# A change to a kernel

A Trainium2 kernel in raw Bass. Each change is traced through the code before it is run; then its result is given, and at the end why.

## The inputs

The reference program's inputs, by name, type and shape:

~~~text
x: float32 [1250, 1024]
src: int32 [20000]
dst: int32 [20000]
edge_type_8: int32 [20000]
L0_gnn_weight: float32 [8, 1024, 1024]
L0_gnn_root: float32 [1024, 1024]
L0_gnn_bias: float32 [1024]
L0_gnn_w_gate: float32 [2048, 1024]
L0_gnn_b_gate: float32 [1024]
L1_gnn_W: float32 [1024, 1024]
L1_gnn_b: float32 [1024]
~~~

## The kernel

This version passes the check below. Parts that the changes do not touch are left out, as marked.

~~~python
import concourse.bass as bass
from concourse import mybir
from contextlib import ExitStack
F32 = mybir.dt.float32
F32R = mybir.dt.float32r
# ... lines 6 to 12 stand in the diff
P = 128
N, D, R, E = 1250, 1024, 8, 20000
NT = (N + P - 1) // P
NPAD = NT * P
LAST = N - (NT - 1) * P
KT = D // P
# ... lines 19 to 26 stand in the diff
EPS = 1e-5
UNITS_Y = 2 * R
TILES_BODY = 2 * NT
# ... lines 30 to 42 stand in the diff
PLACE_TILE = 19
PLACE_TILES = 5
CHUNK = 16
CHUNKS = ECOL // CHUNK
SORT_TILES = PLACE_TILE + PLACE_TILES * CHUNKS
# ... lines 48 to 69 stand in the diff
    def link(self, ins):
        ins.then_inc(self.sem, 1)
        self.at = self.at + 1
        self.eng.wait_ge(self.sem, self.at)
def gnn_resnorm_kernel(nc, x, src, dst, edge_type, w_rel, w_root, b_root, w_gate, b_gate, w_gcn, b_gcn, out):
    def dram(name, shape, dt=F32):
        return nc.dram_tensor(name, shape, dt, kind="Internal").ap()
# ... lines 77 to 83 stand in the diff
    edge_d = dram("edge_rows", (2, E), F16)
    ctx = ExitStack()
    with ctx:
        KB = 1024
        base = (nc.sbuf_base + 63) // 64 * 64
# ... lines 89 to 94 left out
        def place(name, shape, dt, where, skip=0):
            return nc.alloc_sbuf_tensor_at(name, shape, dt, offset=at[where] + skip)
        def small(name, shape, dt):
            nonlocal base
            t = nc.alloc_sbuf_tensor_at(name, shape, dt, offset=base)
            size = mybir.dt.size(dt)
            for s in shape[1:]:
                size *= s
            base += (size + 31) // 32 * 32
            return t
# ... lines 105 to 108 left out
        WORK = place("WORK", [P, 7 * D], F32, "work")
        SPHI = place("SPHI", [P, 2 * D], F32R, "split_hi")
        SPLO = place("SPLO", [P, 2 * D], F32R, "split_lo")
        STAGE = place("STAGE", [P, 2, HW], F32, "stage")
        ONEHOT = place("ONEHOT", [P, SLOTS, P], F32R, "onehot")
# ... lines 114 to 125 left out
        BIAS_GCN = place("BIAS_GCN", [P, D], F32, "xt_hi", 4 * NPAD * 4)
# ... lines 127 to 132 left out
        sp_hi = SPHI[:, :].rearrange("p (r n) -> p r n", r=SLOTS)
# ... lines 134 to 142 stand in the diff
        XIN = WORK[:, 5 * D:7 * D].rearrange("p (r n) -> p r n", r=2)
        ROOT = WORK[:, 6 * D:7 * D]
# ... lines 145 to 160 left out
        DSTHOT = place("DSTHOT", [P, HOTS, NCOL], BF16, "split_hi")
        SRCHOT = place("SRCHOT", [P, HOTS, P], BF16, "raw_w", KB)
        TALLY = place("TALLY", [P, 2, NCOL], I32, "split_hi", HOTS * NCOL * 2)
        WORTH = place("WORTH", [P, ETILES], F32, "raw_w")
# ... lines 165 to 174 left out
        def field(name, shape, dt):
            nonlocal fields_at
            t = place(name, shape, dt, "work", fields_at)
            size = mybir.dt.size(dt)
            for s in shape[1:]:
                size *= s
            fields_at += (size + 31) // 32 * 32
            return t
# ... lines 183 to 188 left out
        CARRY = field("CARRY", [P, CHUNKS, NT], F32)
# ... lines 190 to 201 left out
        FIRST = field("FIRST", [EPART, CHUNK], F32)
        SHARE = field("SHARE", [EPART, CHUNK], F32)
# ... lines 204 to 210 stand in the diff
        RREC = place("RREC", [P, 2, RING, 4], I32, "records", 16 * ETILES)
        IOTA = small("IOTA", [P, P], F16)
# ... lines 213 to 224 stand in the diff
        DEG_MAX = small("DEG_MAX", [P, 1], F32)
        LARGE = small("LARGE", [1, 1], I32)
        STATS = small("STATS", [P, 2, 6], F32)
        MV = small("MV", [P, 2], F32)
        VAR = small("VAR", [P, 1], F32)
# ... lines 230 to 236 stand in the diff
            return ctx.enter_context(nc.semaphore(name))
# ... lines 238 to 254 left out
        rows_total = sem("rows_total")
        offsets = sem("offsets")
        pos_ready = sem("pos_ready")
# ... lines 258 to 269 left out
        hot_ready = sem("hot_ready")
        src_fields = sem("src_fields")
        src_hot_ready = sem("src_hot_ready")
        cells_done = sem("cells_done")
# ... lines 274 to 276 left out
        cells_taken = sem("cells_taken")
        cells_added = sem("cells_added")
# ... lines 279 to 292 stand in the diff
        u0_turned = sem("u0_turned")
# ... lines 294 to 301 left out
        u_in = sem("u_in")
# ... lines 303 to 345 left out
        def u_parts(t):
            cols = slice(HW, D) if t == 1 else slice(0, HW)
# ... lines 348 to 374 left out
        def after(eng, s, value):
            if not (isinstance(value, int) and value <= 0):
                eng.wait_ge(s, value)
        @block.sync
        def _(sp):
# ... lines 380 to 417 left out
            def load_root(t):
                sp.dma_start(ROOT.rearrange("p (h n) -> p h n", h=2), root_d[bass.ds(t * P, P), :, :]).then_inc(u_in, 16)
            def load_u(t):
                after(sp, u_ready, t)
                sp.dma_start(SUMS, agg_d[bass.ds(t * P, P), :]).then_inc(u_in, 16)
# ... lines 423 to 429 stand in the diff
                if t == 2:
# ... lines 431 to 434 left out
                for rows, part in ((GATE[t % 2].rearrange("p (h n) -> p h n", h=2), gate_d), (gate_upper_of(t), upper_d)):
                    sp.dma_start(rows, part[bass.ds(t * P, P), :, :]).then_inc(gate_in[t % 2], 16)
# ... lines 437 to 457 left out
                load_gate_slice(1, t)
# ... lines 459 to 467 stand in the diff
            load_gate(0)
# ... lines 469 to 479 left out
            def load_c(d, b):
                after(sp, c_split, d - 1)
                sp.dma_start(CIN[b][:, :], count_d[:, bass.ds(d * NPAD, NPAD)]).then_inc(c_in[b], 16)
# ... lines 483 to 505 left out
        def _(pool):
# ... lines 507 to 509 left out
            nc.gpsimd.affine_select(out=IDENT[:, :], in_=IDENT[:, :], compare_op=ALU.not_equal, fill=1.0, base=0,
                                    pattern=[[-1, P]], channel_multiplier=1).then_inc(consts, 1)
            nc.gpsimd.iota(IOTA[:, :], pattern=[[1, P]], base=0, channel_multiplier=0,
                           allow_small_or_imprecise_dtypes=True).then_inc(consts, 1)
            nc.gpsimd.iota(LANE[:, :], pattern=[[0, 1]], base=0, channel_multiplier=1,
                           allow_small_or_imprecise_dtypes=True).then_inc(consts, 1)
# ... lines 516 to 522 stand in the diff
            nc.gpsimd.memset(PADREC[:, :, 2:3].bitcast(F32), -1.0).then_inc(pad_set, 1)
# ... lines 524 to 548 left out
            for i in range(turns):
                pool.wait_ge(pos_ready, i + 1)
# ... lines 551 to 556 left out
            pool.dma_start(REC[:, :, :].rearrange("p t f -> p (t f)"),
                           rec_d.rearrange("(p t) f -> p (t f)", p=P)).then_inc(sorted_in, 16)
# ... lines 559 to 594 stand in the diff
# ... lines 595 to 624 left out
        def _(pe):
# ... lines 626 to 637 left out
            def gemm(i, jt, b, first_unit=False):
# ... lines 639 to 647 left out
                for k in range(4 * b, 4 * b + 4):
                    if first_unit and t == 0:
                        pe.wait_ge(w_split, k + 1)
                    for n, (lhs, rhs) in enumerate(((xhi, whi), (xhi, wlo), (xlo, whi))):
                        last = pe.matmul(PG[:, bank, :], lhs[:, k, t * P:(t + 1) * P], rhs[:, j % 2, k, :],
# ... lines 653 to 675 stand in the diff
# ... lines 676 to 714 left out
            def turn_u0(t):
# ... lines 716 to 719 left out
                slot = row_slot(rows_hi, t)
# ... lines 721 to 738 left out
            def half_tile(s):
# ... lines 740 to 744 left out
                t, h = divmod(s - STEPS_GEMM, 2)
# ... lines 746 to 757 stand in the diff
# ... lines 758 to 761 left out
            for q in range(2, SORT_TILES):
                for b in range(2):
                    gemm(q // TILES_BODY, q % TILES_BODY, b, first_unit=q < NT)
# ... lines 765 to 776 stand in the diff
                for k in range(KT // 2):
                    last = pe.transpose(PM[:, 0, k * P:(k + 1) * P], USUM[:, HW + k * P:HW + (k + 1) * P], IDENT[:, :])
# ... lines 779 to 908 left out
        def _(act):
# ... lines 910 to 916 left out
            def w_high(k, high, raw):
                nc.scalar.activation(high[:, k, :], raw[:, k, :], ACT.Copy).then_inc(w_hi, 1)
            def evac(i, jt):
# ... lines 920 to 923 left out
                nc.scalar.activation(STAGE[:, b, :], PG[:, jt % 4, :], ACT.Copy).then_inc(evac_done, 1)
            def store_y(i, jt):
# ... lines 926 to 928 left out
                act.dma_start(y_d[bass.ds(q * P, P), :], STAGE[:, b, :]).then_inc(y_out[b], 16)
            def w_high_next(i, jt):
                j, k = jt // NT, jt % NT - 1
                b = (j + 1) % 2
# ... lines 933 to 957 stand in the diff
            def take_upper(n):
                act.wait_ge(upper_done, n + 1)
                act.wait_ge(y_out[n % 2], 16 * ((UNITS_Y + 4) * NT // 2 + n // 2))
                nc.scalar.activation(STAGE[:, n % 2, :], PG[:, upper_bank(n), :], ACT.Copy).then_inc(upper_taken, 1)
            def store_upper(n):
                row = ((UNITS_Y + 4 + n % 2) * NT + n // 2) * P
                act.wait_ge(upper_taken, n + 1)
                act.dma_start(y_d[row:row + P, :], STAGE[:, n % 2, :]).then_inc(y_out[n % 2], 16)
            def tile_end(s):
# ... lines 967 to 971 left out
# ... lines 972 to 990 stand in the diff
# ... lines 991 to 993 left out
            for jt in range(TILES_BODY - 1):
                evac(0, jt)
                store_y(0, jt)
# ... lines 997 to 1006 stand in the diff
# ... lines 1007 to 1009 left out
                    nc.scalar.activation(gcn_hi[:, k, cols], gcn_raw_of(h, slice(k, k + 1))[:, 0, :], ACT.Copy).then_inc(gcn_high_done, 1)
            def u_high(t):
# ... lines 1012 to 1014 left out
                nc.scalar.activation(u_parts(t)[0], PM[:, 0, :], ACT.Copy).then_inc(u_hi, 1)
# ... lines 1016 to 1091 left out
        def _(dve):
# ... lines 1093 to 1135 left out
            def key_hots(c, b):
                cols = slice(c * CHUNK, (c + 1) * CHUNK)
# ... lines 1138 to 1141 left out
            def hot_chunk(c):
# ... lines 1143 to 1146 left out
                cols = slice(c * CHUNK, (c + 1) * CHUNK)
# ... lines 1148 to 1150 left out
            def take_histogram(c):
# ... lines 1152 to 1154 left out
                V.tensor_copy(BEFORE[0][:, c, :, :], PM[:, 2, 0:CHUNK * NT].rearrange("p (e g) -> p e g", e=CHUNK)).then_inc(hist_taken, 1)
            def degrees():
                take_histogram(CHUNKS - 1)
# ... lines 1158 to 1166 stand in the diff
                link(V.tensor_tensor(COUNT_16[:, 0, :], COUNT_I[:, 0, :], COUNT_I[:, 1, :], ALU.subtract))
# ... lines 1168 to 1175 left out
            def group_starts():
# ... lines 1177 to 1179 left out
                link(V.tensor_copy(T10[:, 1, :], T10I[:, :]))
                link(V.memset(T10[:, 2, 0:1], 0.0))
# ... lines 1182 to 1196 stand in the diff
                                     CARRY[:, c, :].unsqueeze(1).to_broadcast([P, CHUNK - 1, NT]), ALU.add))
                link(V.tensor_scalar(START_LOW[:, :, :], START_I[:, :, :], SPLIT - 1, None, ALU.bitwise_and))
# ... lines 1199 to 1203 left out
                V.tensor_scalar(LANEHOT[:, :, 0:EPART], EDGE_ROWS[:, 0, :].rearrange("p (e q) -> p e q", e=CHUNK), LANE[:, 0:1], None,
                                ALU.is_equal).then_inc(lanes_ready, 1)
            def ranks_a(c):
                cols = slice(c * CHUNK, (c + 1) * CHUNK)
# ... lines 1208 to 1214 left out
            def shares(c):
# ... lines 1216 to 1223 left out
                link(V.tensor_reduce(SHARE[:, :], KEY_PART[:, :, :], AXIS_X, ALU.add))
            def positions(c):
# ... lines 1226 to 1236 stand in the diff
                elif q == 1:
# ... lines 1238 to 1255 left out
                elif q >= PLACE_TILE:
                    c, part = divmod(q - PLACE_TILE, PLACE_TILES)
# ... lines 1258 to 1264 stand in the diff
                        ranks_b(c)
                    elif part == 3:
                        shares(c)
                    else:
# ... lines 1269 to 1276 stand in the diff
                V.tensor_reduce(DEG_MAX[:, :], DEG[:, :], AXIS_X, ALU.max).then_inc(deg_max_ready, 1)
# ... lines 1278 to 1283 left out
                V.tensor_scalar(t_half, t_dst, 1, None, ALU.arith_shift_right)
# ... lines 1285 to 1348 stand in the diff
                V.tensor_tensor(rows, rows, row_slot(rows_lo, t), ALU.add).then_inc(u0_summed, 1)
            def u0_low(t):
                dve.wait_ge(u0_hi, t + 1)
                V.tensor_tensor(turned_slot(xlo, t), PG[:, 0, :].rearrange("p (k n) -> p k n", n=P),
                                turned_slot(xhi, t).bitcast(F32), ALU.subtract).then_inc(u0_split, 1)
            def upper_gate_work(s):
                t, odd = divmod(s - (STEPS_GEMM - 7), 2)
                if 0 <= t < NT and not odd:
                    u0_sum(t)
# ... lines 1358 to 1374 stand in the diff
                    x_low(1)
# ... lines 1376 to 1381 left out
            def start_sums(run):
                dve.wait_ge(bias_in, run * 16 + 16)
                V.tensor_copy(U[:, 1:NT, :], U[:, 0:1, :].to_broadcast([P, NT - 1, HW])).then_inc(work_clear, 1)
                dve.wait_ge(work_clear, run + 1)
# ... lines 1386 to 1393 stand in the diff
            for row in raw[:4]:
                last = V.memset(row, 0.0)
            last.then_inc(rows_free, 1)
# ... lines 1397 to 1411 stand in the diff
                if t == 0:
# ... lines 1413 to 1416 left out
                V.tensor_tensor(USUM[:, HW:D], U[:, t, :], ROOT[:, HW:D], ALU.add).then_inc(u_ready, 1)
            def gcn_low(k):
# ... lines 1419 to 1421 left out
                V.tensor_tensor(gcn_lo[:, k, 0:HW], gcn_raw_of(0, slice(k, k + 1))[:, 0, :], gcn_hi[:, k, 0:HW].bitcast(F32),
                                ALU.subtract).then_inc(gcn_split[0], 1)
# ... lines 1424 to 1534 left out
            def counts_high(d, b):
# ... lines 1536 to 1540 left out
                V.tensor_copy(counts_of(d, b)[0], CIN[b][:, :]).then_inc(c_high, 1)
            def counts_low(d, b):
                dve.wait_ge(c_high, d + 1)
                high, low = counts_of(d, b)
                V.tensor_tensor(low, CIN[b][:, :], high.bitcast(F32), ALU.subtract).then_inc(c_split, 1)
# ... lines 1546 to 1548 left out
            def finish(d, b):
# ... lines 1550 to 1552 left out
                    return
# ... lines 1554 to 1560 stand in the diff
                dve.wait_ge(res_in[b], (d - b) * 8 + 16)
                link(V.scalar_tensor_tensor(y, y, 0.0, res[b], ALU.max, ALU.add))
                norm(y, out_ready, d + NT)
            def finish_halves(d, b):
                y = result[b]
                after(dve, out_done[b], (d - b) * 8)
                dve.wait_ge(res_in[b], (d - b) * 8 + 16)
# ... lines 1568 to 1574 stand in the diff
                link(last)
# ... lines 1576 to 1612 left out
~~~

## The check

Each version is built for the chip and then run in the instruction-level simulator with its race detector on. The run must end, and the outputs must be finite and agree with the reference within bounds. A version can fail by a data race, a semaphore race, a deadlock, NaN or inf, wrong values, a read of memory that it has not written, or a refusal by the build. The simulator fills memory that was never written with NaN and refuses most reads of bytes that still belong to an earlier tile.

## Change 1, to the kernel above

~~~diff
--- before.py
+++ after.py
@@ -6,7 +6,7 @@
 F16 = mybir.dt.float16
 BF16 = mybir.dt.bfloat16
 I32 = mybir.dt.int32
-I16 = mybir.dt.int16
+U16 = mybir.dt.uint16
 ALU = mybir.AluOpType
 ACT = mybir.ActivationFunctionType
 AXIS_X = mybir.AxisListType.X
@@ -19,8 +19,9 @@
 HW = 512
 EPART, ECOL = 125, E // 125
 EROWS = ECOL // 2
-NPAIR = (E // 2 + N // 2 + NT * (P - 1)) // P
-ETILES = 2 * NPAIR
+PER = 3
+NTRI = ((E + (PER - 1) * N) // PER + NT * (P - 1)) // P
+ETILES = PER * NTRI
 NKEY = NT * R
 FAR = 1 << 20
 RING = 8
@@ -30,13 +31,14 @@
 SUBSTEPS = 2 * TILES_BODY
 YROWS = R * NPAD
 NCOL = NPAD // 2
-HIGH_CELL = 1 << 16
+HIGH_CELL = 1 << 15
+ROUND = float(3 << 22)
 SPLIT = 1024
 EXACT = 256
-AHEAD = 2
-HOTS = 8
+HOTS = 2 * PER
 EARLY = 5
 SLOTS = 4
+RAWS = 8
 EDGE_TILE = 3
 HIST_TILE = 4
 PREFIX_TILE = 16
@@ -48,22 +50,21 @@
 SETUP_STEP = 148
 COUNT_FROM, COUNT_TO = 150, 216
 RUN0_FROM, RUN0_TO = 229, 315
-RUN1_FROM, RUN1_TO = 324, 413
+RUN1_FROM, RUN1_TO = 325, 413
 TURN0_STEP = 417
 SUMS0_STEP, ROWS1_STEP = 219, 321
 LEAD = 2
 STEPS_GEMM = SUBSTEPS * (UNITS_Y + 4) // 2
 STEPS_ALL = STEPS_GEMM + 2 * NT
-def spread(start, end, count=NPAIR):
+def spread(start, end, count=NTRI):
     steps = end - start
     bounds = [k * count // steps for k in range(steps + 1)]
     return {start + k: range(bounds[k], bounds[k + 1]) for k in range(steps)}
-COUNT_GROUPS = NPAIR // 2
-COUNT_PAIRS = {s: range(2 * these.start, 2 * these.stop) for s, these in spread(COUNT_FROM, COUNT_TO, COUNT_GROUPS).items()}
-RUN0_PAIRS = spread(RUN0_FROM, RUN0_TO)
-RUN1_PAIRS = spread(RUN1_FROM, RUN1_TO)
-def ahead(pairs):
-    return {s - LEAD: these for s, these in pairs.items()}
+COUNT_TRIS = spread(COUNT_FROM, COUNT_TO)
+RUN0_TRIS = spread(RUN0_FROM, RUN0_TO)
+RUN1_TRIS = spread(RUN1_FROM, RUN1_TO)
+def ahead(tris):
+    return {s - LEAD: these for s, these in tris.items()}
 class Chain:
     def __init__(self, eng, sem):
         self.eng, self.sem, self.at = eng, sem, 0
@@ -77,7 +78,7 @@
     y_d = dram("y", ((UNITS_Y + 6) * NPAD, HW))
     agg_d = dram("agg", (NPAD, HW))
     x1_d = dram("x1", (NPAD, D))
-    count_d = dram("edge_count", (P, NT * NPAD), I16)
+    count_d = dram("edge_count", (P, NT * NPAD), U16)
     hhi_d = dram("h_hi", (KT * P, D))
     hlo_d = dram("h_lo", (KT * P, D))
     rec_d = dram("records", (P * ETILES, 4), I32)
@@ -134,9 +135,9 @@
         sp_lo = SPLO[:, :].rearrange("p (r n) -> p r n", r=SLOTS)
         HST_HI = place("HST_HI", [P, D], F32R, "stage")
         HST_LO = place("HST_LO", [P, D], F32R, "xt_hi", (UT + D) * 4)
-        CIN = [place("CIN0", [P, NPAD], I16, "raw_w"), place("CIN1", [P, NPAD], I16, "stage")]
+        CIN = [place("CIN0", [P, NPAD], U16, "raw_w"), place("CIN1", [P, NPAD], U16, "stage")]
         U = WORK[:, 0:NT * HW].rearrange("p (g n) -> p g n", g=NT)
-        COUNT = WORK[:, 0:NT * NPAD // 2].bitcast(I16).rearrange("p (g n) -> p g n", g=NT)
+        COUNT = WORK[:, 0:NT * NPAD // 2].bitcast(U16).rearrange("p (g n) -> p g n", g=NT)
         RAW2 = place("RAW2", [P, 2, HW], F32, "raw_w")
         RAW3 = place("RAW3", [P, 2, HW], F32, "early")
         raw = [WORK[:, 5 * D + r * HW:5 * D + (r + 1) * HW] for r in range(4)] + [RAW2[:, 0, :], RAW2[:, 1, :], RAW3[:, 0, :], RAW3[:, 1, :]]
@@ -204,7 +205,8 @@
         O_POS = field("O_POS", [EPART, CHUNK], I32)
         O_LANE = field("O_LANE", [EPART, CHUNK], I32)
         O_TILE = field("O_TILE", [EPART, CHUNK], I32)
-        O_HALF = field("O_HALF", [EPART, CHUNK], I32)
+        O_THIRD = field("O_THIRD", [EPART, CHUNK], F32)
+        O_ROW = field("O_ROW", [EPART, CHUNK], F32)
         assert fields_at <= at["raw_w"] - at["work"] + 4 * KB
         KEY = place("KEY", [EPART, ECOL], F32, "onehot")
         REC = place("REC", [P, ETILES, 4], I32, "records")
@@ -213,12 +215,15 @@
         IDX = small("IDX", [P, 2, RING], I32)
         LANE = small("LANE", [P, 1], F32)
         IDENT = small("IDENT", [P, P], F32)
-        GROUP = small("GROUP", [1, NPAIR], I32)
+        GROUP = small("GROUP", [1, NTRI], I32)
         DINV = small("DINV", [P, NT], F32)
+        DINV_OUT = small("DINV_OUT", [P, NT], F32)
+        LANE_I = small("LANE_I", [P, 1], I32)
+        CELL_WORTH = small("CELL_WORTH", [P, 2], F32)
         SRC_LOC = place("SRC_LOC", [P, ETILES], F32, "early")
-        CELL = place("CELL", [P, ETILES], F32, "early", 4 * ETILES)
-        ADDR = place("ADDR", [EPART, ECOL], I32, "early", 8 * ETILES)
-        COLS = place("COLS", [P, NCOL], F16, "early", 8 * ETILES + 4 * ECOL)
+        CELL = place("CELL", [P, ETILES], F32, "early", 832)
+        ADDR = place("ADDR", [EPART, ECOL], I32, "early", 1664)
+        COLS = place("COLS", [P, NCOL], F16, "early", 1664 + 4 * ECOL)
         T10 = place("T10", [P, 4, NT], F32, "onehot", 768)
         T10I = place("T10I", [P, NT], I32, "onehot", 928)
         DEG = place("DEG", [P, NT], F32, "onehot", 1792)
@@ -230,7 +235,7 @@
         RSTD = small("RSTD", [P, 1], F32)
         MINUS_HALF = small("MINUS_HALF", [P, NT], F32)
         assert base <= nc.sbuf_usable_end, (base, nc.sbuf_usable_end)
-        PAIRSUM = place("PAIRSUM", [1, 2, NPAIR], F32, "onehot", 1024)
+        TRISUM = place("TRISUM", [1, 2, NTRI], F32, "onehot", 1024)
         PG = ctx.enter_context(nc.psum_tensor("PG", [P, 4, HW], F32))
         PM = ctx.enter_context(nc.psum_tensor("PM", [P, 4, HW], F32))
         def sem(name):
@@ -279,14 +284,14 @@
         count_out = sem("count_out")
         work_clear = sem("work_clear")
         rows_free = sem("rows_free")
-        got = [sem(f"got{b}") for b in range(2 * SLOTS)]
+        got = [sem(f"got{b}") for b in range(RAWS)]
         row_scaled = sem("row_scaled")
-        pair_summed = sem("pair_summed")
+        row_added = sem("row_added")
         msg_hi = sem("msg_hi")
         msg_split = sem("msg_split")
-        pair_ready = sem("pair_ready")
-        pair_done = sem("pair_done")
-        pair_added = sem("pair_added")
+        tri_ready = sem("tri_ready")
+        tri_done = sem("tri_done")
+        tri_added = sem("tri_added")
         agg_out = sem("agg_out")
         u0_in = [sem(f"u0_in{b}") for b in range(4)]
         u0_summed = sem("u0_summed")
@@ -423,7 +428,7 @@
                 load_root(t)
             def load_gate(t):
                 if t == 0:
-                    sp.wait_ge(pair_done, 2 * NPAIR)
+                    sp.wait_ge(tri_done, 2 * NTRI)
                 if t == 1:
                     sp.wait_ge(u_ready, 2)
                     sp.wait_ge(u0_turned, NT)
@@ -459,9 +464,9 @@
             for t in range(NT // 2, KT):
                 sp.wait_ge(upper_done, 2 * (t - 2))
                 load_gate_slice(1, t)
-            sp.wait_ge(msg_split, 2 * NPAIR - 2)
+            sp.wait_ge(msg_split, 2 * NTRI - 2)
             load_root(0)
-            sp.wait_ge(msg_split, 2 * NPAIR - 1)
+            sp.wait_ge(msg_split, 2 * NTRI - 1)
             sp.dma_start(USUM[:, 0:HW], agg_d[0:P, :]).then_inc(sums0_in, 16)
             sp.wait_ge(u0_summed, NT)
             sp.dma_start(BIAS_GATE[:, :], b_gate.partition_broadcast(P)).then_inc(bias_gate_in, 16)
@@ -516,7 +521,7 @@
             nc.gpsimd.iota(COLS[:, :], pattern=[[1, NCOL]], base=0, channel_multiplier=0,
                            allow_small_or_imprecise_dtypes=True).then_inc(consts, 1)
             nc.gpsimd.memset(MINUS_HALF[:, :], -0.5).then_inc(consts, 1)
-            nc.gpsimd.iota(PAIRSUM[:, 1, :], pattern=[[P, NPAIR]], base=0, channel_multiplier=0,
+            nc.gpsimd.iota(TRISUM[:, 1, :], pattern=[[P, NTRI]], base=0, channel_multiplier=0,
                            allow_small_or_imprecise_dtypes=True).then_inc(consts, 1)
             nc.gpsimd.memset(PADREC[:, :, 0:1], FAR).then_inc(pad_set, 1)
             nc.gpsimd.memset(PADREC[:, :, 1:2], 0).then_inc(pad_set, 1)
@@ -559,36 +564,42 @@
             pool.wait_ge(sorted_in, 16)
             pool.wait_ge(deg_ready, 1)
             nc.gpsimd.tensor_tensor(DINV[:, :], DEG[:, :], MINUS_HALF[:, :], ALU.pow).then_inc(dinv_ready, 1)
-            def src_hot(pair):
-                after(pool, cells_done, pair + AHEAD + 1 - HOTS // 2)
-                for e in range(2):
-                    tile = 2 * pair + e
+            def src_hot(tri):
+                after(pool, cells_done, tri - 1)
+                for e in range(PER):
+                    tile = PER * tri + e
                     last = nc.gpsimd.tensor_scalar(SRCHOT[:, tile % HOTS, :], IOTA[:, 0:P], SRC_LOC[:, tile:tile + 1], None,
                                                    ALU.is_equal)
                 last.then_inc(src_hot_ready, 1)
             pool.wait_ge(src_fields, 1)
-            for pair in range(NPAIR):
-                src_hot(pair)
-            pool.wait_ge(cells_added, NPAIR + AHEAD)
+            for tri in range(NTRI):
+                src_hot(tri)
+            pool.wait_ge(cells_added, NTRI)
             pool.dma_start(count_d, COUNT.rearrange("p g n -> p (g n)")).then_inc(count_out, 16)
             def bias_into_sums(run):
                 pool.dma_start(U[:, 0, :], b_root[run * HW:(run + 1) * HW].partition_broadcast(P)).then_inc(bias_in, 16)
             pool.wait_ge(count_out, 16)
             bias_into_sums(0)
+            def row_free(row):
+                tri, e = divmod(row, PER)
+                if e == PER - 1:
+                    after(pool, msg_split, tri + 1)
+                else:
+                    after(pool, row_added, (PER - 1) * tri + e + 1)
             for run in range(2):
                 for b in range(2):
                     pool.wait_ge(y_out[b], 16 * R * NT // 2 * (run + 1))
                 pool.wait_ge(rows_free, run + 1)
                 for tile in range(ETILES):
-                    pair = tile // 2 + run * NPAIR
-                    after(pool, msg_split if tile % 2 else pair_summed, pair - (SLOTS - 1))
+                    row_free(run * ETILES + tile - RAWS)
                     pool.sem_inc(passed_pool, 1)
+                    slot = (run * ETILES + tile) % RAWS
                     pool.indirect_dma_start(
-                        out=raw[tile % (2 * SLOTS)], out_offset=None, in_=y_d[0:(run + 1) * YROWS, :],
+                        out=raw[slot], out_offset=None, in_=y_d[0:(run + 1) * YROWS, :],
                         in_offset=bass.IndirectOffsetOnAxis(ap=REC[:, tile, 0:1], axis=0),
-                        bounds_check=(run + 1) * YROWS - 1, oob_is_err=False).then_inc(got[tile % (2 * SLOTS)], 16)
+                        bounds_check=(run + 1) * YROWS - 1, oob_is_err=False).then_inc(got[slot], 16)
                 if run == 0:
-                    pool.wait_ge(pair_added, NPAIR)
+                    pool.wait_ge(tri_added, NTRI)
                     pool.dma_start(agg_d[0:NPAD, :].rearrange("(g p) n -> p g n", p=P), U).then_inc(agg_out, 16)
                     pool.wait_ge(agg_out, 16)
                     bias_into_sums(1)
@@ -653,23 +664,24 @@
                                          start=(k == 0 and n == 0), stop=(k == KT - 1 and n == 2))
                 if b == 1:
                     last.then_inc(gemm_done, 1)
-            def count_pair(pair, n):
-                pe.wait_ge(hot_ready, pair + 1)
-                pe.wait_ge(src_hot_ready, pair + 1)
-                pe.wait_ge(cells_taken, pair + (AHEAD - 1))
-                for e in range(2):
+            def count_tri(tri):
+                pe.wait_ge(hot_ready, tri + 1)
+                pe.wait_ge(src_hot_ready, tri + 1)
+                after(pe, cells_taken, tri - 1)
+                for e in range(PER):
+                    slot = (PER * tri + e) % HOTS
                     for h in range(2):
-                        last = pe.matmul(PM[:, 2 * (n % 2) + h, 0:NCOL // 2], SRCHOT[:, (2 * n + e) % HOTS, :],
-                                         DSTHOT[:, (2 * n + e) % HOTS, h * (NCOL // 2):(h + 1) * (NCOL // 2)],
-                                         start=(e == 0), stop=(e == 1))
+                        last = pe.matmul(PM[:, 2 * (tri % 2) + h, 0:NCOL // 2], SRCHOT[:, slot, :],
+                                         DSTHOT[:, slot, h * (NCOL // 2):(h + 1) * (NCOL // 2)],
+                                         start=(e == 0), stop=(e == PER - 1))
                 last.then_inc(cells_done, 1)
-            def message_pair(pair, slot, run):
-                pair = pair + run * NPAIR
-                pe.wait_ge(pair_ready, pair + 1)
-                pe.wait_ge(msg_split, pair + 1)
-                after(pe, pair_added, pair + 1 - SLOTS)
+            def message_tri(tri, run):
+                slot, tri = tri % SLOTS, tri + run * NTRI
+                pe.wait_ge(tri_ready, tri + 1)
+                pe.wait_ge(msg_split, tri + 1)
+                after(pe, tri_added, tri + 1 - SLOTS)
                 pe.matmul(PM[:, slot, :], ONEHOT[:, slot, :], sp_hi[:, slot, :], start=True, stop=False)
-                pe.matmul(PM[:, slot, :], ONEHOT[:, slot, :], sp_lo[:, slot, :], start=False, stop=True).then_inc(pair_done, 1)
+                pe.matmul(PM[:, slot, :], ONEHOT[:, slot, :], sp_lo[:, slot, :], start=False, stop=True).then_inc(tri_done, 1)
             def turn_edges():
                 pe.wait_ge(edge_cast, 1)
                 pe.wait_ge(x_split, 2 * 4)
@@ -746,12 +758,11 @@
                 if h == 0 and t + 1 < NT:
                     turn_u0(t + 1)
                 gate_upper(t, h)
-            def steps(start, end, pairs={}, pair_step=None):
+            def steps(start, end, tris={}, tri_step=None):
                 for s in range(start, end):
                     half_tile(s)
-                    for pair in pairs.get(s, ()):
-                        pair_step(pair, pair)
-            pe.sem_inc(cells_done, AHEAD)
+                    for tri in tris.get(s, ()):
+                        tri_step(tri)
             turn_x(0)
             turn_x(1)
             for b in range(2):
@@ -765,12 +776,12 @@
                 if q + 2 < NT:
                     turn_x(q + 2)
                 sort_matmuls(q)
-            steps(2 * SORT_TILES, RUN0_FROM, COUNT_PAIRS, count_pair)
+            steps(2 * SORT_TILES, RUN0_FROM, COUNT_TRIS, count_tri)
             pe.wait_ge(deg_max_ready, 1)
-            pe.wait_ge(cells_taken, NPAIR + AHEAD)
+            pe.wait_ge(cells_taken, NTRI)
             pe.transpose(PM[:, 3, 0:P], DEG_MAX[:, 0:1].to_broadcast([P, P]), IDENT[:, :]).then_inc(deg_max_turned, 1)
-            steps(RUN0_FROM, RUN1_FROM, RUN0_PAIRS, lambda pair, n: message_pair(pair, n % SLOTS, 0))
-            steps(RUN1_FROM, TURN0_STEP, RUN1_PAIRS, lambda pair, n: message_pair(pair, n % SLOTS, 1))
+            steps(RUN0_FROM, RUN1_FROM, RUN0_TRIS, lambda tri: message_tri(tri, 0))
+            steps(RUN1_FROM, TURN0_STEP, RUN1_TRIS, lambda tri: message_tri(tri, 1))
             def turn_u(t):
                 pe.wait_ge(u_ready, t + 1)
                 after(pe, u_split, t)
@@ -933,25 +944,27 @@
                 if 0 <= k < KT:
                     act.wait_ge(w_in[b][k], 16 * (i + j + 1))
                     w_high(k, whi[:, b, :, :], wraw[:, b, :, :])
-            def scale_row(pair, slot, run):
-                act.wait_ge(got[2 * slot], 16 * (run * NPAIR // SLOTS + pair // SLOTS + 1))
-                nc.scalar.activation(raw[2 * slot], raw[2 * slot], ACT.Copy,
-                                     scale=REC[:, 2 * pair, 1:2].bitcast(F32)).then_inc(row_scaled, 1)
-            def msg_high(pair, slot, run):
-                act.wait_ge(pair_summed, run * NPAIR + pair + 1)
-                after(act, pair_done, run * NPAIR + pair + 1 - SLOTS)
-                nc.scalar.activation(sp_hi[:, slot, :], raw[2 * slot + 1], ACT.Copy).then_inc(msg_hi, 1)
-            def message(pair, run):
-                if pair == 0:
-                    scale_row(0, 0, run)
-                if pair + 1 < NPAIR:
-                    scale_row(pair + 1, (pair + 1) % SLOTS, run)
-                msg_high(pair, pair % SLOTS, run)
-            def take_counts(pair, n):
-                act.wait_ge(cells_done, pair + (1 + AHEAD))
-                act.wait_ge(cells_added, pair + (AHEAD - 1))
-                nc.scalar.activation(TALLY[:, n % 2, :].rearrange("p (h n) -> p h n", h=2),
-                                     PM[:, 2 * (n % 2):2 * (n % 2) + 2, 0:NCOL // 2], ACT.Copy).then_inc(cells_taken, 1)
+            def scale_row(tri, run):
+                row = run * ETILES + PER * tri
+                act.wait_ge(got[row % RAWS], 16 * (row // RAWS + 1))
+                nc.scalar.activation(raw[row % RAWS], raw[row % RAWS], ACT.Copy,
+                                     scale=REC[:, PER * tri, 1:2].bitcast(F32)).then_inc(row_scaled, 1)
+            def msg_high(tri, run):
+                n, row = run * NTRI + tri, run * ETILES + PER * tri + PER - 1
+                act.wait_ge(row_added, (PER - 1) * (n + 1))
+                after(act, tri_done, n + 1 - SLOTS)
+                nc.scalar.activation(sp_hi[:, tri % SLOTS, :], raw[row % RAWS], ACT.Copy).then_inc(msg_hi, 1)
+            def message(tri, run):
+                if tri == 0:
+                    scale_row(0, run)
+                if tri + 1 < NTRI:
+                    scale_row(tri + 1, run)
+                msg_high(tri, run)
+            def take_counts(tri):
+                act.wait_ge(cells_done, tri + 1)
+                after(act, cells_added, tri - 1)
+                nc.scalar.activation(TALLY[:, tri % 2, :].rearrange("p (h n) -> p h n", h=2),
+                                     PM[:, 2 * (tri % 2):2 * (tri % 2) + 2, 0:NCOL // 2], ACT.Copy, scale=2.0).then_inc(cells_taken, 1)
             def u0_high(t):
                 act.wait_ge(u0_turned, t + 1)
                 nc.scalar.activation(turned_slot(xhi, t), PG[:, 0, :].rearrange("p (k n) -> p k n", n=P), ACT.Copy).then_inc(u0_hi, 1)
@@ -972,19 +985,18 @@
                 w_high_next(i, jt)
                 if s <= STEPS_GEMM:
                     store_y(i, jt)
-            def steps(start, end, pairs={}, run=None):
+            def steps(start, end, tris={}, run=None):
                 for s in range(start, end):
                     if s % 2 == 0:
                         tile_end(s)
                     if s > STEPS_GEMM:
                         take_upper(s - STEPS_GEMM - 1)
                         store_upper(s - STEPS_GEMM - 1)
-                    for pair in pairs.get(s, ()):
+                    for tri in tris.get(s, ()):
                         if run is None:
-                            take_counts(pair, pair)
+                            take_counts(tri)
                         else:
-                            message(pair, run)
-            act.sem_inc(cells_taken, AHEAD)
+                            message(tri, run)
             x_high(0)
             for k in range(KT):
                 if k == 2:
@@ -997,10 +1009,10 @@
                 if jt + 2 < NT:
                     x_high(jt + 2)
                 w_high_next(0, jt)
-            steps(SUBSTEPS, RUN0_FROM - LEAD, COUNT_PAIRS)
+            steps(SUBSTEPS, RUN0_FROM - LEAD, COUNT_TRIS)
             act.wait_ge(sorted_in, 16)
-            steps(RUN0_FROM - LEAD, RUN1_FROM - LEAD, ahead(RUN0_PAIRS), 0)
-            steps(RUN1_FROM - LEAD, TURN0_STEP, ahead(RUN1_PAIRS), 1)
+            steps(RUN0_FROM - LEAD, RUN1_FROM - LEAD, ahead(RUN0_TRIS), 0)
+            steps(RUN1_FROM - LEAD, TURN0_STEP, ahead(RUN1_TRIS), 1)
             def gcn_high(h, ks):
                 cols = slice(h * HW, (h + 1) * HW)
                 for k in ks:
@@ -1158,9 +1170,8 @@
                 link(V.tensor_reduce(DEG[:, :], PM[:, 3, 0:NKEY].rearrange("p (g r) -> p g r", g=NT), AXIS_X, ALU.add))
                 V.tensor_scalar(DEG[:, :], DEG[:, :], 1.0, None, ALU.add).then_inc(deg_ready, 1)
                 dve.wait_ge(deg_ready, 1)
-                link(V.tensor_copy(T10I[:, :], DEG[:, :]))
-                link(V.tensor_scalar(T10I[:, :], T10I[:, :], 1, None, ALU.logical_shift_right))
-                V.tensor_copy(T10[:, 0, :], T10I[:, :]).then_inc(rows_total, 1)
+                link(V.tensor_scalar(T10[:, 0, :], DEG[:, :], 1.0 / PER, None, ALU.mult))
+                V.tensor_scalar(T10[:, 0, :], T10[:, 0, :], ROUND, ROUND, ALU.add, ALU.subtract).then_inc(rows_total, 1)
                 link(V.tensor_copy(COUNT_I[:, 0, :], PM[:, 3, 0:NKEY]))
                 link(V.tensor_scalar(COUNT_I[:, 1, :], COUNT_I[:, 0, :], SPLIT - 1, None, ALU.bitwise_and))
                 V.tensor_copy(COUNT_16[:, 1, :], COUNT_I[:, 1, :])
@@ -1182,15 +1193,15 @@
                 for g in range(1, NT):
                     link(V.tensor_tensor(T10[:, 2, g:g + 1], T10[:, 2, g - 1:g], T10[:, 1, g - 1:g], ALU.add))
                 link(V.tensor_tensor(T10[:, 3, :], PM[:, 0, 0:NT], T10[:, 2, :], ALU.add))
-                link(V.scalar_tensor_tensor(CARRY[:, :, :], T10[:, 3, :].unsqueeze(1).to_broadcast([P, CHUNKS, NT]), 2.0,
+                link(V.scalar_tensor_tensor(CARRY[:, :, :], T10[:, 3, :].unsqueeze(1).to_broadcast([P, CHUNKS, NT]), float(PER),
                                             CARRY[:, :, :], ALU.mult, ALU.add))
-            def pair_groups():
+            def tri_groups():
                 dve.wait_ge(consts, 6)
-                link(V.memset(PAIRSUM[:, 0, :], 0.0))
+                link(V.memset(TRISUM[:, 0, :], 0.0))
                 for g in range(1, NT):
-                    link(V.scalar_tensor_tensor(PAIRSUM[:, 0, :], PAIRSUM[:, 1, :], T10[0:1, 2, g:g + 1], PAIRSUM[:, 0, :],
+                    link(V.scalar_tensor_tensor(TRISUM[:, 0, :], TRISUM[:, 1, :], T10[0:1, 2, g:g + 1], TRISUM[:, 0, :],
                                                 ALU.is_ge, ALU.add))
-                link(V.tensor_copy(GROUP[:, :], PAIRSUM[:, 0, :]))
+                link(V.tensor_copy(GROUP[:, :], TRISUM[:, 0, :]))
             def chunk_starts(c):
                 V.tensor_copy(START_I[:, 0, :], CARRY[:, c, :])
                 link(V.tensor_tensor(START_I[:, 1:CHUNK, :], BEFORE[0][:, c, 0:CHUNK - 1, :],
@@ -1226,11 +1237,14 @@
                 cols = slice(c * CHUNK, (c + 1) * CHUNK)
                 V.reciprocal(REC[0:EPART, cols, 1].bitcast(F32), SHARE[:, :])
                 link(V.tensor_tensor(O_POS[:, :], FIRST[:, :], RANK[:, :], ALU.add))
-                V.tensor_scalar(O_LANE[:, :], O_POS[:, :], 1, P - 1, ALU.logical_shift_right, ALU.bitwise_and)
-                V.tensor_scalar(O_HALF[:, :], O_POS[:, :], 1, None, ALU.bitwise_and)
-                link(V.tensor_scalar(O_TILE[:, :], O_POS[:, :], 8, 1, ALU.logical_shift_right, ALU.logical_shift_left))
-                link(V.tensor_tensor(O_TILE[:, :], O_TILE[:, :], O_HALF[:, :], ALU.add))
-                V.scalar_tensor_tensor(ADDR[:, cols], O_LANE[:, :], float(ETILES), O_TILE[:, :], ALU.mult, ALU.add).then_inc(pos_ready, 1)
+                link(V.tensor_scalar(O_THIRD[:, :], O_POS[:, :], 1.0, 1.0 / PER, ALU.subtract, ALU.mult))
+                link(V.tensor_scalar(O_ROW[:, :], O_THIRD[:, :], ROUND, ROUND, ALU.add, ALU.subtract))
+                V.tensor_copy(O_LANE[:, :], O_ROW[:, :])
+                link(V.scalar_tensor_tensor(O_THIRD[:, :], O_ROW[:, :], -float(PER), O_POS[:, :], ALU.mult, ALU.add))
+                V.tensor_scalar(O_TILE[:, :], O_LANE[:, :], 7, None, ALU.logical_shift_right)
+                link(V.tensor_scalar(O_LANE[:, :], O_LANE[:, :], P - 1, None, ALU.bitwise_and))
+                link(V.scalar_tensor_tensor(O_THIRD[:, :], O_TILE[:, :], float(PER), O_THIRD[:, :], ALU.mult, ALU.add))
+                V.scalar_tensor_tensor(ADDR[:, cols], O_LANE[:, :], float(ETILES), O_THIRD[:, :], ALU.mult, ALU.add).then_inc(pos_ready, 1)
             def sort_step(q):
                 if q == 0:
                     edge_rows()
@@ -1258,7 +1272,7 @@
                     if part == 0:
                         chunk_starts(c)
                         if c == 0:
-                            pair_groups()
+                            tri_groups()
                     elif part == 1:
                         ranks_a(c)
                     elif part == 2:
@@ -1269,8 +1283,12 @@
                         positions(c)
             def clear_counts():
                 link(V.memset(WORK[:, 0:NT * NPAD // 2].bitcast(I32), 0))
+                link(V.tensor_copy(LANE_I[:, :], LANE[:, :]))
+                link(V.tensor_scalar(LANE_I[:, :], LANE_I[:, :], 1, None, ALU.bitwise_and))
+                V.tensor_scalar(CELL_WORTH[:, 0:1], LANE_I[:, :], -1.0, 2.0, ALU.mult, ALU.add)
+                link(V.tensor_scalar(CELL_WORTH[:, 1:2], LANE_I[:, :], 0.5, 0.5, ALU.mult, ALU.add))
                 for g in range(NT):
-                    last = V.tensor_copy(COUNT[:, g, g * P:(g + 1) * P], IDENT[:, :])
+                    last = V.tensor_scalar(COUNT[:, g, g * P:(g + 1) * P], IDENT[:, :], CELL_WORTH[:, 0:1], None, ALU.mult)
                 link(last)
             def count_setup():
                 dve.wait_ge(deg_ready, 1)
@@ -1285,64 +1303,65 @@
                 link(V.tensor_scalar(t_odd, t_dst, 1, None, ALU.bitwise_and))
                 V.tensor_scalar(WORTH[:, :], t_odd, float(HIGH_CELL - 1), 1.0, ALU.mult, ALU.add)
                 link(V.scalar_tensor_tensor(CELL[:, :], t_grp, float(P // 2), t_half, ALU.mult, ALU.add))
-            def count_hot(pair, n):
-                after(dve, cells_done, pair + AHEAD + 1 - HOTS // 2)
-                for e in range(2):
-                    s = (2 * n + e) % HOTS
-                    tile = bass.ds(pair * 2 + e, 1)
-                    last = V.tensor_scalar(DSTHOT[:, s, :], COLS[:, :], CELL[:, tile], WORTH[:, tile], ALU.is_equal, ALU.mult)
+            def count_hot(tri):
+                after(dve, cells_done, tri - 1)
+                for e in range(PER):
+                    tile = PER * tri + e
+                    last = V.tensor_scalar(DSTHOT[:, tile % HOTS, :], COLS[:, :], CELL[:, tile:tile + 1], WORTH[:, tile:tile + 1],
+                                           ALU.is_equal, ALU.mult)
                 last.then_inc(hot_ready, 1)
-            def group_of(pair):
-                return dve.value_load(GROUP[0:1, bass.ds(pair, 1)], min_val=0, max_val=NT - 1)
-            def count_add(pair, n):
-                g = group_of(pair)
-                dve.wait_ge(cells_taken, pair + 1 + AHEAD)
+            def group_of(tri):
+                return dve.value_load(GROUP[0:1, tri:tri + 1], min_val=0, max_val=NT - 1)
+            def count_add(tri):
+                g = group_of(tri)
+                dve.wait_ge(cells_taken, tri + 1)
                 acc = COUNT[:, bass.ds(g, 1), :].rearrange("p a n -> p (a n)")
-                V.tensor_tensor(acc, acc, TALLY[:, n % 2, :].bitcast(I16), ALU.add).then_inc(cells_added, 1)
-                dve.wait_ge(cells_added, pair + 1 + AHEAD)
-            def msg_sum(pair, slot, run):
-                dve.wait_ge(got[2 * slot + 1], 16 * (run * NPAIR // SLOTS + pair // SLOTS + 1))
-                dve.wait_ge(row_scaled, run * NPAIR + pair + 1)
-                V.scalar_tensor_tensor(raw[2 * slot + 1], raw[2 * slot + 1], REC[:, 2 * pair + 1, 1:2].bitcast(F32),
-                                       raw[2 * slot], ALU.mult, ALU.add).then_inc(pair_summed, 1)
-                V.tensor_scalar(ONEHOT[:, slot, :], IOTA[:, 0:P], REC[:, 2 * pair, 2:3].bitcast(F32), None,
-                                ALU.is_equal).then_inc(pair_ready, 1)
-            def msg_low(pair, slot, run):
-                dve.wait_ge(msg_hi, run * NPAIR + pair + 1)
-                V.tensor_tensor(sp_lo[:, slot, :], raw[2 * slot + 1], sp_hi[:, slot, :].bitcast(F32),
+                V.tensor_tensor(acc, acc, TALLY[:, tri % 2, :].bitcast(U16), ALU.add).then_inc(cells_added, 1)
+                dve.wait_ge(cells_added, tri + 1)
+            def count_step(tri):
+                if tri > 0:
+                    count_add(tri - 1)
+                if tri + 1 < NTRI:
+                    count_hot(tri + 1)
+                else:
+                    count_add(tri)
+            def add_row(tri, e, run):
+                row, n = run * ETILES + PER * tri + e, run * NTRI + tri
+                this = raw[row % RAWS]
+                dve.wait_ge(got[row % RAWS], 16 * (row // RAWS + 1))
+                if e == 1:
+                    dve.wait_ge(row_scaled, n + 1)
+                else:
+                    dve.wait_ge(row_added, (PER - 1) * n + e - 1)
+                V.scalar_tensor_tensor(this, this, REC[:, PER * tri + e, 1:2].bitcast(F32), raw[(row - 1) % RAWS], ALU.mult,
+                                       ALU.add).then_inc(row_added, 1)
+            def msg_hot(tri):
+                V.tensor_scalar(ONEHOT[:, tri % SLOTS, :], IOTA[:, 0:P], REC[:, PER * tri, 2:3].bitcast(F32), None,
+                                ALU.is_equal).then_inc(tri_ready, 1)
+            def msg_low(tri, run):
+                row, slot = run * ETILES + PER * tri + PER - 1, tri % SLOTS
+                dve.wait_ge(msg_hi, run * NTRI + tri + 1)
+                V.tensor_tensor(sp_lo[:, slot, :], raw[row % RAWS], sp_hi[:, slot, :].bitcast(F32),
                                 ALU.subtract).then_inc(msg_split, 1)
-            def msg_add(pair, n, run):
-                g = group_of(pair)
-                dve.wait_ge(pair_done, pair + (run * NPAIR + 1))
+            def msg_add(tri, run):
+                g = group_of(tri)
+                dve.wait_ge(tri_done, tri + (run * NTRI + 1))
                 acc = U[:, bass.ds(g, 1), :].rearrange("p a n -> p (a n)")
-                V.tensor_tensor(acc, acc, PM[:, n % SLOTS, :], ALU.add).then_inc(pair_added, 1)
-                dve.wait_ge(pair_added, pair + (run * NPAIR + 1))
-            def count_hots(group):
-                for pair in (2 * group, 2 * group + 1):
-                    count_hot(pair, pair)
-            def count_adds(group):
-                for pair in (2 * group, 2 * group + 1):
-                    count_add(pair, pair)
-            def count_step(pair):
-                group, odd = divmod(pair, 2)
-                if odd:
-                    return
-                if group > 0:
-                    count_adds(group - 1)
-                if group + 1 < COUNT_GROUPS:
-                    count_hots(group + 1)
-                else:
-                    count_adds(group)
-            def message_step(pair, run):
-                if run == 1 and pair == 0:
+                V.tensor_tensor(acc, acc, PM[:, tri % SLOTS, :], ALU.add).then_inc(tri_added, 1)
+                dve.wait_ge(tri_added, tri + (run * NTRI + 1))
+            def message_step(tri, run):
+                if run == 1 and tri == 0:
                     start_sums(1)
-                msg_sum(pair, pair % SLOTS, run)
-                if pair >= SLOTS - 1:
-                    msg_add(pair - (SLOTS - 1), pair - (SLOTS - 1), run)
-                msg_low(pair, pair % SLOTS, run)
+                add_row(tri, 1, run)
+                msg_hot(tri)
+                for e in range(2, PER):
+                    add_row(tri, e, run)
+                if tri >= SLOTS - 1:
+                    msg_add(tri - (SLOTS - 1), run)
+                msg_low(tri, run)
             def last_adds(run):
-                for pair in range(NPAIR - (SLOTS - 1), NPAIR):
-                    msg_add(pair, pair, run)
+                for tri in range(NTRI - (SLOTS - 1), NTRI):
+                    msg_add(tri, run)
             def u0_sum(t):
                 dve.wait_ge(u0_in[t % 4], 32 * (t // 4 + 1))
                 rows = row_slot(rows_hi, t)
@@ -1358,17 +1377,16 @@
                 t, odd = divmod(s - (STEPS_GEMM - 2), 2)
                 if 0 <= t < NT and not odd:
                     u0_low(t)
-            def steps(start, end, pairs={}, pair_step=None, messages={}, run=None):
+            def steps(start, end, tris={}, tri_step=None, messages={}, run=None):
                 for s in range(start, end):
-                    for pair in pairs.get(s, ()):
-                        pair_step(pair)
+                    for tri in tris.get(s, ()):
+                        tri_step(tri)
                     if s % 2 == 0 and s % SUBSTEPS > 0:
                         w_low_next(s // SUBSTEPS, s % SUBSTEPS // 2 - 1)
                     if s >= STEPS_GEMM - 12:
                         upper_gate_work(s)
-                    for pair in messages.get(s, ()):
-                        message_step(pair, run)
-            dve.sem_inc(cells_added, AHEAD)
+                    for tri in messages.get(s, ()):
+                        message_step(tri, run)
             x_low(0)
             for k in range(KT):
                 if k == 2:
@@ -1386,8 +1404,8 @@
             clear_counts()
             steps(2 * SORT_TILES + 1, SETUP_STEP)
             count_setup()
-            count_hots(0)
-            steps(SETUP_STEP, SUMS0_STEP, COUNT_PAIRS, count_step)
+            count_hot(0)
+            steps(SETUP_STEP, SUMS0_STEP, COUNT_TRIS, count_step)
             for row in raw[4:]:
                 V.memset(row, 0.0)
             dve.wait_ge(count_out, 16)
@@ -1397,15 +1415,16 @@
             start_sums(0)
             steps(SUMS0_STEP, RUN0_FROM - LEAD)
             dve.wait_ge(dinv_ready, 1)
+            link(V.tensor_scalar(DINV_OUT[:, :], DINV[:, :], CELL_WORTH[:, 1:2], None, ALU.mult))
             dve.wait_ge(deg_max_turned, 1)
             link(V.tensor_reduce(DEG_MAX[0:1, :], PM[0:1, 3, 0:P], AXIS_X, ALU.max))
             V.tensor_scalar(LARGE[:, :], DEG_MAX[0:1, :], float(EXACT), None, ALU.is_gt).then_inc(large_ready, 1)
-            steps(RUN0_FROM - LEAD, RUN0_TO, messages=ahead(RUN0_PAIRS), run=0)
+            steps(RUN0_FROM - LEAD, RUN0_TO, messages=ahead(RUN0_TRIS), run=0)
             last_adds(0)
             steps(RUN0_TO, ROWS1_STEP)
             V.tensor_scalar(REC[:, :, 0], REC[:, :, 0], float(YROWS), None, ALU.add).then_inc(rows_free, 1)
             steps(ROWS1_STEP, RUN1_FROM - LEAD)
-            steps(RUN1_FROM - LEAD, RUN1_TO, messages=ahead(RUN1_PAIRS), run=1)
+            steps(RUN1_FROM - LEAD, RUN1_TO, messages=ahead(RUN1_TRIS), run=1)
             last_adds(1)
             def make_u(t):
                 dve.wait_ge(u_in, t * 32 + 16)
@@ -1554,7 +1573,7 @@
                 dve.wait_ge(conv_done, d + 1)
                 after(dve, out_done[b], (d - b) * 8)
                 for h in range(2):
-                    last = V.scalar_tensor_tensor(y[:, h * HW:(h + 1) * HW], PG[:, 2 * b + h, :], DINV[:, bass.ds(d, 1)],
+                    last = V.scalar_tensor_tensor(y[:, h * HW:(h + 1) * HW], PG[:, 2 * b + h, :], DINV_OUT[:, bass.ds(d, 1)],
                                                   BIAS_GCN[:, h * HW:(h + 1) * HW], ALU.mult, ALU.add)
                 last.then_inc(conv_read, 1)
                 dve.wait_ge(conv_read, d + 1)
@@ -1568,7 +1587,7 @@
                 for h in range(2):
                     half = y[:, h * HW:(h + 1) * HW]
                     dve.wait_ge(conv_done, d + h + 1)
-                    link(V.scalar_tensor_tensor(half, PG[:, 2 * b + h, :], DINV[:, d:d + 1], BIAS_GCN[:, h * HW:(h + 1) * HW],
+                    link(V.scalar_tensor_tensor(half, PG[:, 2 * b + h, :], DINV_OUT[:, d:d + 1], BIAS_GCN[:, h * HW:(h + 1) * HW],
                                                 ALU.mult, ALU.add))
                     link(V.scalar_tensor_tensor(half, half, 0.0, res[b][:, h * HW:(h + 1) * HW], ALU.max, ALU.add))
                     last = V.bn_stats(STATS[:, h, :], half)
~~~

### Trace

1. Hunks in order.
- I16 becomes U16 for `count_d`, `CIN` and `COUNT`.
- `PER = 3`, `NTRI` and `ETILES` replace the pair counts; `HIGH_CELL` becomes 1<<15; `HOTS = 6`, `RAWS = 8`.
- `RUN1_FROM` moves from 324 to 325, and the spreads count triples.
- New fields are `O_THIRD`, `O_ROW`, `DINV_OUT`, `LANE_I` and `CELL_WORTH`. `CELL`, `ADDR`, `COLS` move inside "early"; `TRISUM` replaces `PAIRSUM`.
- Semaphores: `row_added` replaces `pair_summed`; `tri_ready`, `tri_done`, `tri_added` replace the pair ones; the AHEAD pre-increments go.
- SP: thresholds of `load_gate(0)`, `load_root(0)` and the `USUM` load.
- Pool: `src_hot`, `row_free`, gathers into `raw[slot]`.
- PE: `count_tri`, `message_tri`, banks of PM.
- ACT: `scale_row`, `msg_high`, `take_counts` with scale 2.0.
- DVE: rounding arithmetic, count cells, `add_row`, `msg_low`, `DINV_OUT` in `finish` and `finish_halves`.

2. Constants. NTRI = ((20000 + 2·1250)//3 + 10·127)//128 = 8770//128 = 68, so ETILES = 204. Each destination takes ceil(e/3) rows, at most 7500 in all, and each of ten groups rounds up to 128, so 68 triples suffice. NTRI % 4 = 0, but ETILES % 8 = 4, so run 1 starts at raw slot 4.

3. Space. `SRC_LOC` takes 816 bytes, below 832; `CELL` ends at 1648, below 1664; `ADDR` takes 640 to 2304; `COLS` takes 1280 to 3584, within the 4096 bytes that RAW3 spans. `WORTH` takes 816 of the 1024 before `SRCHOT`. `TRISUM` ends at 1024 + 544 = 1568, before `DEG` at 1792. The small tensors grow by 128 − 96 = 32 bytes. The extents of "records" and of the fields are in left-out lines, so those totals cannot be formed.

4. Does rounding give the right row? For 0-based position 3k+r, (pos − 1)/3 is k−1/3, k or k+1/3, and adding and subtracting 1.5·2^23 in fp32 gives k. `DEG` is e+1, so round((e+1)/3) is ceil(e/3) for e = 3k, 3k+1, 3k+2. The remainder `pos − 3·row` is 0..2, and the address is lane·204 + 3·tile + remainder, matching "(p t) f". `O_LANE` is copied, then a linked op follows before it is read; the skill's VectorE page says one intervening op or a semaphore removes the stale read. The in-place mask of `O_LANE` follows a reader on the same queue, whose op starts after the earlier pipe empties.

5. Do packed counts stay exact? A triple has at most 384 edges; 384·32768 = 12,582,912, below 2^24. Scaling by 2 is exact and puts the odd column in the upper half-word with weight 1 and the even column in the lower with weight 2. The worst cell is 2·20001 = 40002, below 65536, so U16 holds it. The diagonal gets 2 on even lanes and 1 on odd; `CELL_WORTH[:, 1]` gives 0.5 and 1, which `DINV_OUT` applies per output lane. The values agree.

6. Count pipeline. Triple 0 waits for no earlier cells; `count_hot(1)` needs `cells_done` ≥ 0. For triple 33, PE needs `cells_taken` ≥ 32, meaning triple 31 has left the same PM banks; hots 99..101 mod 6 = 3..5 were last used by triple 31, and `cells_done` ≥ 32 covers it. ACT needs `cells_added` ≥ 32 for `TALLY[1]`. Step 182 holds triples 32 and 33: DVE issues `count_hot(33)` before `count_add(32)`, so PE can advance. Step 215 holds 66 and 67; 67 adds the last. No cycle appears.

7. Raw ring. Row 0 frees nothing: divmod(−8, 3) = (−3, 1), value −4. Row 8 waits for row 0: `row_added` ≥ 1, the op that reads raw[0]. Row 10 waits for row 2: `msg_split` ≥ 1. Row 204 (run 1, slot 4) waits for row 196 = (65, 1): `row_added` ≥ 132. `got` thresholds use the global row, 16·(row//8 + 1), right in both runs. ACT's `scale_row(t+1)` needs row 3t+3, which needs row 3t−5, triple t−2 with e = 1, already added. No deadlock here.

8. Message slots. For n = 70, `ONEHOT` slot 2 was last read by n = 66, in run 0, and `last_adds(0)` waited for it. Within a run, the preceding step's `msg_add(tri−4)` has waited for the same slot. `sp_hi` waits `tri_done` ≥ n−3, and PM waits `tri_added` ≥ n−3. These hold.

9. Now the raw ring's outside users. `ROOT = WORK[:, 6 * D:7 * D]`, and `raw` has `WORK[:, 5 * D + r * HW:5 * D + (r + 1) * HW]` for r in 0..3. With D = 1024 and HW = 512, raw[2] and raw[3] are exactly `ROOT`. SP does `sp.wait_ge(msg_split, 2 * NTRI - 2)`, then `load_root(0)`, whose single printed line is a DMA into `ROOT`. Are raw[2] and raw[3] free when `msg_split` = 134? That value means n = 0..133 are split. n = 134 (run 1, tri 66) has rows 204 + 198 .. 204 + 200 = 402, 403, 404, slots 2, 3, 4. n = 135 has rows 405..407, slots 5, 6, 7. So slots 2 and 3 are still to be used. In the old version the last two pairs used raw[4..7], so the same "minus two" was safe there.

10. Could another wait close this? `scale_row(66, 1)` runs on ACT before `msg_high(65, 1)`, so raw[2] is already scaled when `msg_split` reaches 134. DVE then, after that very increment, runs `add_row(66, 1, 1)`: it reads raw[2], and reads and writes raw[3]; `add_row(66, 2, 1)` reads raw[3] again. SP and DVE both proceed from the same `msg_split` = 134. The preceding SP loop waits at most `upper_done` ≥ 10, from PE's tiles around step 409. Triple 66 is met by PE only at step 411 (86·68//88 = 66), so `upper_done` does not imply that DVE finished it. The gather of row 403 is also not waited for by SP. Nothing printed orders the root load after these accesses.

11. Other SP loads: `load_gate(0)` waits for all 136 `tri_done`. The `USUM` load at 135 comes when only slots 5..7 are live. These add no earlier fault.

12. Weighing: the arithmetic, count pipeline and ring close. The unordered pair is the SP DMA into `ROOT` against DVE's reads and write of raw[2] and raw[3] for n = 134, present on every schedule. If the DMA landed first the sums would also be wrong, but a race detector meets the unordered access first. The forecast is a data race in SBUF.

Verdict before the run: it fails with a data race (chance of passing: 4 in 100).

### Result

The version failed with a data race.

~~~text
RaceCondition: Single-core race (core 0)
WRITE(WORK_53) without proper synchronization with prior op READ(WORK_53) which is DVE instruction #1553, but this WRITE is only synchronized with DVE instructions through #1551. The current op is SDMA packets on HWDGE queue of SP (qSPDynamicHW) engines 0,1,2,3,4,5,6,7,8,9,10,11,12,13,14,15 (#209 on engine 0).
Prior Instruction I-21890 : DVE TensorScalarPtr wait:S[row_scaled]>=135 out=[dt.float32@WORK_53_set+6656:[[7168, 128], [1, 512]]] in=[dt.float32@WORK_53_set+6656:[[7168, 128], [1, 512]], dt.float32@REC_121_set+797:[[816, 128], [1, 1]], dt.float32@WORK_53_set+6144:[[7168, 128], [1, 512]]] op0=AluOpType.mult reverse0=False op1=AluOpType.add reverse1=False apply_transpose=False is_tensor_scalar_addr=False is_scalar_tensor_tensor=True is_tensor_tensor_scan=False negate_second_output=False  update:S[row_added]++1
Current Instruction I-693 :  SP DMACopy wait:S[msg_split]>=134 out=[dt.float32@WORK_53_set+6144:[[7168, 128], [512, 2], [1, 512]]] in=[dt.float32@y_set+10485760:[[512, 128], [655360, 2], [1, 512]]] queue=qSPDynamicHW mode=Copy oob_is_err=True cce_op=AluOpType.bypass single_packet=False ant_dge_precooked=True  update:S[u_in]+=16
~~~

## Trying a fix

Step 9 found it: I-693 is `load_root(0)` at `msg_split` 134, writing `WORK` from 6144; I-21890 is `add_row(66, 1, 1)`, `row_scaled` 135, reading columns 6144 and 6656. The load needs `msg_split` 135, whose increment follows triple 134's last `raw[3]` read. Step 11's loads hold.

~~~diff
--- before.py
+++ after.py
@@ -465,5 +465,5 @@
                 sp.wait_ge(upper_done, 2 * (t - 2))
                 load_gate_slice(1, t)
-            sp.wait_ge(msg_split, 2 * NTRI - 2)
+            sp.wait_ge(msg_split, 2 * NTRI - 1)
             load_root(0)
             sp.wait_ge(msg_split, 2 * NTRI - 1)
~~~

At `msg_split` 135, `msg_low(66, 1)` has followed both adds of n = 134; n = 135 uses only slots 5 to 7, so `ROOT` is free. SP waited for 135 next anyway, and DVE reaches it before `make_u` needs the root, so no deadlock is added; the second wait becomes redundant. `USUM` likely lies on slots 4 and 5, where only the lower half is loaded. Remaining risk is a hidden fault in later overlays or the values. Chance of passing: 83 in 100.

The patched version passed the check.

The pass confirms that waiting for `msg_split` 135 orders `load_root(0)` after triple 134's accesses to `raw[2]` and `raw[3]` in the simulator; the patched version was not run on a chip. It cures the fault. That the load "needs" 135 was too strong: the wait orders slightly more than it must, since `ROOT` is free after the second `add_row` of that triple, before `msg_low`. Placing `USUM` on slots 4 and 5 was a guess at left-out lines.

## Why change 1 failed

The deciding rule is in the code: a load may overwrite reused bytes only when their last access is ordered before it; for SP's load against DVE's accesses here that takes a semaphore wait, direct or through other waits. Before the change, `NPAIR` was 92, so the last two pairs had slots 2 and 3 of four and kept off `ROOT`. The Trainium skill's architecture page calls unsynced concurrent access a real hazard, so on a chip root rows or message sums could be corrupted too (not run).

The trace in hindsight. Steps 9 and 10 decided it, and they hold. Step 10's reading of `upper_done` rests partly on left-out lines, and step 11's view of the `USUM` load rests on the unprinted place of `USUM`. Step 3 left the "records" and fields totals open; the patched version builds and passes the check with the same sizes, which settles that they fit there. Step 4's last reason is too broad: by the Trainium skill's VectorE page, a Vector instruction that is not held may start before the earlier pipe has emptied, and the two `O_LANE` ops start in one quadrant; the passing run reported no race there. That version also bears out, in the simulator and for the inputs run only, the rounding, packed counts and ring waits of steps 4 to 8. No second fault showed.

To carry over. When a change alters how items map to the slots of a ring (buffers per item, item count or ring size), recompute which slots the last items occupy, and recheck every outside access that overlaps the ring and waits on an "all but the last k" count.
